# A change to a kernel

A Trainium2 kernel in raw Bass. Each change is traced through the code before it is run; then its result is given, and at the end why.

## The inputs

From the reference program:

~~~python
kernel_name = 'mk_rec_standalone_d1_rec_r8_1b6151'
~~~

The reference program's inputs, by name, type and shape:

~~~text
r_user_dense: float32 [1024, 25]
r_user_id: int32 [1024]
r_item_id: int32 [1024]
r_item_category: int32 [1024]
r_item_dur_bkt: int32 [1024]
r_item_dense: float32 [1024, 3]
r_history_seq: int32 [1024, 200]
L0_rec_user_W: float32 [25000, 64]
L0_rec_item_W: float32 [62500, 64]
L0_rec_cat_W: float32 [1000, 16]
L0_rec_dur_W: float32 [20, 8]
L0_rec_hist_W: float32 [62501, 64]
L0_rec_aW0: float32 [256, 64]
L0_rec_ab0: float32 [64]
L0_rec_aW1: float32 [64, 32]
L0_rec_ab1: float32 [32]
L0_rec_aW2: float32 [32, 1]
L0_rec_ab2: float32 [1]
L0_rec_mW0: float32 [244, 256]
L0_rec_mb0: float32 [256]
L0_rec_mW1: float32 [256, 128]
L0_rec_mb1: float32 [128]
L0_rec_mW2: float32 [128, 1]
L0_rec_mb2: float32 [1]
~~~

## The kernel

This version passes the check below. Parts that the changes do not touch are left out, as marked.

~~~python
from contextlib import ExitStack
import concourse.bass as bass
from concourse import mybir
ACT = mybir.ActivationFunctionType
ALU = mybir.AluOpType
AX = mybir.AxisListType
F32 = mybir.dt.float32
I32 = mybir.dt.int32
U32 = mybir.dt.uint32
def build_recommender(
    nc, user_dense, user_id, item_id, item_category, item_dur_bkt, item_dense, history_seq,
    user_W, item_W, cat_W, dur_W, hist_W, aW0, ab0, aW1, ab1, aW2, ab2,
    mW0, mb0, mW1, mb1, mW2, mb2, out,
):
    P = 128
    BATCH, HISTORY = history_seq.shape
    TILES = BATCH // P
    D = hist_W.shape[1]
    LAST = hist_W.shape[0] - 1
    LAST_KEY = float(-LAST)
    A0, A1 = aW0.shape[1], aW1.shape[1]
    UNIT = 8
    SLOTS = 2
    HALF = UNIT // 2
    N = HALF * P
    BLOCK = SLOTS * UNIT
    BLOCKS = -(-HISTORY // BLOCK)
    COLS = BLOCKS * BLOCK
    HEAD = 4
    LEAST = (HEAD - 1) * BLOCK
    WHOLE = HEAD - 2
    PARTIAL_START = WHOLE * BLOCK
    PARTIAL_UNITS = (HEAD - WHOLE) * SLOTS
    PARTIAL_COLUMNS = PARTIAL_UNITS * UNIT
    REST_START = HEAD * BLOCK
    C_DIM, DUR_DIM = cat_W.shape[1], dur_W.shape[1]
# ... lines 37 to 43 stand in the diff
    X_HI = D + DENSE
    CD_AT = -(-X_HI // 32) * 32
    CD = C_DIM + DUR_DIM
    X_K = CD_AT + CD
    ACT_COUNTS = 3
    AHEAD = 2
    CAT_CHUNKS = -(-cat_W.shape[0] // P)
    CHUNKS = CAT_CHUNKS + 1
# ... lines 52 to 54 left out
    UNITS = HEAD * SLOTS
# ... lines 56 to 62 left out
    with ctx:
        def sb(name, shape, dt=F32):
            return ctx.enter_context(nc.sbuf_tensor(name, shape, dt))
        def bank(name):
            return ctx.enter_context(nc.psum_tensor(name, [P, N], F32))
        def sem(name):
            return ctx.enter_context(nc.semaphore(name))
        def slot_sems(name):
            return [sem(f"{name}_{s}") for s in range(SLOTS)]
        ids = sb("ids", [P, 4, TILES], I32)
# ... lines 73 to 79 stand in the diff
        unsorted = sb("unsorted", [P, HISTORY])
        top = sb("top", [P, SLOTS, UNIT])
        keys_sorted = sb("keys_sorted", [P, TILES + 2, COLS])
        index_head = sb("index_head", [P, HEAD, BLOCK], U32)
        index_rest = sb("index_rest", [P, BLOCK], U32)
        index_rest_sorted = sb("index_rest_sorted", [P, 2, COLS - REST_START], U32)
# ... lines 86 to 94 stand in the diff
        tile_starts = sb("tile_starts", [P, TILES + AHEAD + 1])
        order_keys = sb("order_keys", [P, TILES])
# ... lines 97 to 100 left out
        rank = sb("rank", [P, TILES])
        rank_in = sb("rank_in", [P, TILES + AHEAD + 1, TILES])
# ... lines 103 to 109 stand in the diff
        back_values = sb("back_values", [P, TILES, TILES])
        back_below = sb("back_below", [P, TILES])
        own_most = sb("own_most", [1, TILES], I32)
        needed = sb("needed", [1, TILES + 3], I32)
# ... lines 114 to 141 left out
        last_score = sb("last_score", [P, TILES])
# ... lines 143 to 149 left out
        fixed = sb("fixed", [P, BLOCK], I32)
        fixed_scores = sb("fixed_scores", [P, BLOCK])
        neg_max = sb("neg_max", [P, 1])
        weighted = sb("weighted", [P, D + 1, E_COLS])
# ... lines 154 to 160 stand in the diff
        row_numbers = sb("row_numbers", [P, CAT_CHUNKS])
        cd_rows = sb("cd_rows", [P, CHUNKS, CD])
        ids_diagonal = sb("ids_diagonal", [P, 2, P])
        one_hot = sb("one_hot", [P, CHUNKS, P])
        xT_hi = sb("xT_hi", [X_K, (TILES + AHEAD) * P])
# ... lines 166 to 168 left out
        neg_mbias2 = sb("neg_mbias2", [P, 1])
# ... lines 170 to 172 left out
        hist_flat = hist[:, :, :, :].rearrange("p u c d -> p (u c d)")
        signs = hist_flat[:, 0:TILES * HISTORY].rearrange("p (t c) -> p t c", t=TILES)
# ... lines 175 to 181 stand in the diff
        p_xT = [p_misc[:, 0:P], p_misc[:, P:2 * P]]
# ... lines 183 to 192 stand in the diff
        history_loaded = sem("history_loaded")
        attention_weights_loaded = sem("attention_weights_loaded")
# ... lines 195 to 200 left out
        numbers_step = sem("numbers_step")
# ... lines 202 to 206 left out
        beaten_summed = sem("beaten_summed")
# ... lines 208 to 219 stand in the diff
        places_ready = sem("places_ready")
        last_scores_ready = sem("last_scores_ready")
        fold_step = sem("fold_step")
        cleared = sem("cleared")
# ... lines 224 to 233 left out
        landed = [slot_sems(f"landed_{v}") for v in range(HEAD)]
        landed_rest = [slot_sems(f"landed_rest_{b}") for b in range(2)]
        rest_pooled = sem("rest_pooled")
# ... lines 237 to 242 stand in the diff
        pool_passed = sem("pool_passed")
# ... lines 244 to 252 left out
        scored = slot_sems("scored")
        last_step = sem("last_step")
        sort_step = sem("sort_step")
        dve_passed = sem("dve_passed")
        block_sorted = sem("block_sorted")
# ... lines 258 to 265 left out
        x_taken = sem("x_taken")
# ... lines 267 to 273 left out
        cd_copied = sem("cd_copied")
# ... lines 275 to 281 left out
        z_ready = sem("z_ready")
# ... lines 283 to 380 left out
        def _(pool):
# ... lines 382 to 385 left out
            nc.gpsimd.affine_select(out=identity[:, :], in_=identity[:, :], compare_op=ALU.not_equal, fill=1.0,
                                    base=0, pattern=[[-1, P]], channel_multiplier=1).then_inc(identity_step, 1)
            nc.gpsimd.memset(cd_rows[:, :, :], 0.0)
# ... lines 389 to 397 stand in the diff
            for t in range(TILES):
                pool.indirect_dma_start(
                    features[:, t, F_USER:F_USER + D], None, user_W,
                    bass.IndirectOffsetOnAxis(ap=ids_clamped[:, 1, t:t + 1], axis=0),
                ).then_inc(users_landed, 16)
            pool.wait_ge(ids_step, 2)
            for t in range(TILES):
                pool.indirect_dma_start(
# ... lines 406 to 416 stand in the diff
                        hist[:, unit, k, :], None, hist_W,
                        bass.IndirectOffsetOnAxis(ap=index[:, k:k + 1], axis=0),
                    ).then_inc(semaphore, 16)
            rest_count = pool.alloc_register("pool_rest_count")
# ... lines 421 to 438 stand in the diff
                    v, s = WHOLE + u // SLOTS, u % SLOTS
                    if start % BLOCK == 0:
                        pool.wait_ge(index_ready[v], t + 1)
                        pool.sem_inc(pool_passed, 1)
# ... lines 443 to 447 left out
                with pool.If(columns > PARTIAL_START):
                    pool.wait_ge(partial_pooled, t + 1)
                    pool.sem_inc(pool_passed, 1)
                    gather_columns(0)
                    with pool.If(columns > REST_START):
                        with pool.Fori(0, REST_PAIRS) as pair:
                            for b in range(2):
                                with pool.If(columns > pair * (2 * BLOCK) + (HEAD + b) * BLOCK):
# ... lines 456 to 458 left out
                                    pool.sem_inc(pool_passed, 1)
                                    for s in range(SLOTS):
# ... lines 461 to 471 stand in the diff
                act.dma_start(ids[:, n, :], per_row(table_ids)).then_inc(ids_loaded, 16)
# ... lines 473 to 483 stand in the diff
                last = nc.scalar.activation(wins[:, 1, j, :], p_order[1][:, :], ACT.Sign, bias=order_bias[:, j:j + 1],
# ... lines 485 to 490 stand in the diff
            act.wait_ge(last_l0, 1)
# ... lines 492 to 496 left out
            nc.scalar.activation(neg_mbias2[:, :], mbias2[:, :], ACT.Copy, scale=-1.0).then_inc(sigmoid_step, 1)
            act.wait_ge(needed_ready, 1)
            base = act.alloc_register("act_blocks")
# ... lines 500 to 513 left out
            def act_unit(g, s):
                act.wait_ge(layer0_done[s], g)
                act.wait_ge(transposed[s], g + 1)
                nc.scalar.activation(histT[:, s, :], p_T[:, :], ACT.Copy).then_inc(copied[s], 1)
# ... lines 518 to 522 left out
            def take_x(u, taken, first):
                if not first:
                    act.wait_ge(small_taken, taken)
# ... lines 526 to 534 stand in the diff
                    ins = nc.scalar.activation(ids_diagonal[:, n, :], identity[:, :], ACT.Copy, scale=small(place))
                ins.then_inc(diagonals_ready, 1)
            def copy_xT(u):
# ... lines 538 to 541 left out
                nc.scalar.activation(xT_hi[0:X_HI, at], p_xT[1][0:X_HI, :], ACT.Copy).then_inc(xT_copied, 1)
            def copy_cd(u):
# ... lines 544 to 546 left out
                nc.scalar.activation(xT_hi[CD_AT:X_K, at], p_cd, ACT.Copy).then_inc(cd_copied, 1)
            def copy_pool(t):
                act.wait_ge(pool_transposed, t + 2)
                nc.scalar.activation(poolT[:, :], p_poolT, ACT.Copy).then_inc(pool_copied, 1)
# ... lines 551 to 566 left out
            def prepare_xT(t):
                copy_pool(t)
                with act.If(t < TILES - AHEAD):
                    copy_xT(t + AHEAD)
# ... lines 571 to 616 left out
        def _(pe):
# ... lines 618 to 621 left out
            for h in range(2):
                for k in range(HALF):
                    j = h * HALF + k
# ... lines 625 to 639 stand in the diff
                    last = nc.tensor.transpose(p_items[c][0:D, k * P:(k + 1) * P], features[:, c * HALF + k, 0:D], identity[:, :])
                last.then_inc(items_transposed, 1)
            pe.wait_ge(fold_step, 4)
            pe.wait_ge(itemT_copied, 2)
            for h in range(2):
                last = nc.tensor.matmul(p_h1[h * A0:(h + 1) * A0, 0:1], w_hist[0:D, 0:A0], last_column[:, :],
                                        start=True, stop=True)
            last.then_inc(last_bias_summed, 1)
            pe.wait_ge(fold_step, 5)
            for h in range(2):
                last = nc.tensor.matmul(p_h0[h * A0:(h + 1) * A0, :], w_last[:, :], natural_itemT[:, h * N:(h + 1) * N],
                                        start=True, stop=True)
            last.then_inc(last_l0, 1)
# ... lines 653 to 658 stand in the diff
            last.then_inc(last_l2, 1)
            pe.wait_ge(last_scored, 1)
            pe.wait_ge(mlp_loaded, MLP_LOADS)
            pe.wait_ge(needed_ready, 1)
            base = pe.alloc_register("pe_blocks")
# ... lines 664 to 669 left out
            def layer2(s, g):
                pe.wait_ge(scored[s], g)
                pe.wait_ge(relu1_done[s], g + 1)
                for k in range(HALF):
                    last = nc.tensor.matmul(p_score[:, s * UNIT + 2 * k:s * UNIT + 2 * k + 2],
                                            h1[:, s, k * P:(k + 1) * P], w2[:, :], start=True, stop=True)
# ... lines 676 to 682 stand in the diff
                    last = nc.tensor.transpose(p_T[:, k * P:(k + 1) * P],
                                               hist[:, unit, 2 * k:2 * k + 2, :].rearrange("p c d -> p (c d)"), identity[:, :])
                last.then_inc(transposed[s], 1)
                layer1(1 - s, g)
                pe.wait_ge(relu0_done[1 - s], g + s)
                pe.sem_inc(pe_passed, 1)
# ... lines 689 to 705 stand in the diff
                pe.wait_ge(diagonals_ready, u + 1)
                pe.sem_inc(pe_passed, 1)
                nc.tensor.transpose(p_xT[0], x_now[:, 0:2 * D], identity[:, :])
                nc.tensor.transpose(p_xT[1][0:X_HI, :], x_now[:, 2 * D:2 * D + X_HI], identity[:, :])
                for n in range(2):
                    last = nc.tensor.matmul(p_ids[:, n * P:(n + 1) * P], ones[:, :], ids_diagonal[:, n, :],
                                            start=True, stop=True)
                last.then_inc(x_transposed, 1)
            def sum_cd(u):
                pe.wait_ge(one_hot_ready, u + 1)
                pe.sem_inc(pe_passed, 1)
                for c in range(CHUNKS):
                    last = nc.tensor.matmul(p_cd, cd_rows[:, c, :], one_hot[:, c, :], start=(c == 0), stop=(c == CHUNKS - 1))
                last.then_inc(cd_summed, 1)
# ... lines 720 to 726 left out
            def transpose_pool(t):
                pe.wait_ge(z_ready, t + 1)
# ... lines 729 to 731 left out
            def sum_m0(t):
                pe.wait_ge(pool_copied, t + 1)
                for m in range(M0 // P):
                    last = nc.tensor.matmul(p_m0[:, m * P:(m + 1) * P], mw0_pool[:, m * P:(m + 1) * P], poolT[:, :],
                                            start=False, stop=m == M0 // P - 1)
                last.then_inc(m0_summed, 1)
            def sum_m1(t):
                pe.wait_ge(m0_ready, t + 1)
                for m in range(M0 // P):
                    last = nc.tensor.matmul(p_m1, mw1[:, m, :], m0[:, m, :], start=(m == 0), stop=(m == M0 // P - 1))
                last.then_inc(m1_summed, 1)
# ... lines 743 to 757 stand in the diff
            def prepare_cd(t):
                with pe.If(t < TILES - AHEAD):
                    sum_cd(t + AHEAD)
                sum_m1(t)
# ... lines 762 to 776 stand in the diff
            transpose_x(1)
            pe.wait_ge(cd_copied, 1)
            sum_cd(1)
            start_m0(0)
            with pe.Fori(0, TILES) as t:
                columns = columns_of(pe, t + 1)
                before = pe.snap(base, min_val=1, max_val=TILES * BLOCKS + 1)
# ... lines 784 to 790 stand in the diff
                for s in range(SLOTS):
                    pe_unit(t, before + 1, s, WHOLE * SLOTS + s, rows_ready[s], t + 1)
                    steps[1, s](t)
# ... lines 794 to 825 left out
        def _(dve):
# ... lines 827 to 834 left out
            nc.vector.memset(last_row[:, D:], 1.0).then_inc(cleared, 1)
            nc.vector.memset(w_hist[:, :], 0.0).then_inc(weights_cleared, 1)
            nc.vector.memset(w_product[:, :], 0.0).then_inc(weights_cleared, 1)
            def clamp_ids(tables, step):
                for n, table, _ in tables:
                    last = nc.vector.tensor_scalar(ids_f[:, n, :], ids[:, n, :], 0.0, float(table.shape[0]), ALU.is_lt, ALU.mult)
                last.then_inc(clamp_step, 1)
                dve.wait_ge(clamp_step, step + 1)
                for n, table, _ in tables:
                    last = nc.vector.tensor_tensor(ids_f[:, n, :], ids_f[:, n, :], ids[:, n, :], ALU.add)
                last.then_inc(clamp_step, 1)
                dve.wait_ge(clamp_step, step + 2)
                for n, table, destination in tables:
                    last = nc.vector.tensor_scalar(destination, ids_f[:, n, :], 0.0, float(table.shape[0] - 1), ALU.max, ALU.min)
                return last
            dve.wait_ge(user_ids_loaded, 16)
# ... lines 851 to 861 stand in the diff
            dve.wait_ge(history_loaded, 16)
            for t in range(ACT_COUNTS, TILES):
                last = nc.vector.tensor_scalar(signs[:, t, :], history[:, t, :], float(LAST), 0.0, ALU.is_lt, ALU.add,
                                               accum_out=counts[:, t:t + 1])
            last.then_inc(counts_step, 1)
            dve.wait_ge(signs_summed, 1)
# ... lines 868 to 874 stand in the diff
            dve.wait_ge(ids_loaded, 16 * 3)
            clamp_ids([(2, cat_W, features[:, :, F_SMALL + CATEGORY]), (3, dur_W, features[:, :, F_SMALL + DURATION]),
                       (0, item_W, ids_clamped[:, 0, :])], 2).then_inc(ids_step, 1)
            dve.wait_ge(order_transposed[0], 1)
            for j in range(TILES):
                last = nc.vector.tensor_scalar(wins[:, 0, j, :], p_order[0][:, :], order_keys[:, j:j + 1], 0.0, ALU.is_gt, ALU.add,
                                               accum_out=beaten[:, j:j + 1])
            last.then_inc(rank_step, 1)
            dve.wait_ge(rank_step, 1)
            dve.wait_ge(beaten_summed, 1)
            nc.vector.scalar_tensor_tensor(out=rank[:, :], in0=beaten_signs[:, :], scalar=0.5, in1=beaten[:, :],
                                           op0=ALU.mult, op1=ALU.add).then_inc(rank_step, 1)
            dve.wait_ge(rank_step, 2)
            tile_by_place = [P, TILES + AHEAD + 1, TILES]
            nc.vector.tensor_tensor(rank_in[:, :, :], rank[:, :].unsqueeze(1).broadcast_to(tile_by_place),
# ... lines 890 to 932 stand in the diff
                nc.vector.tensor_copy(last_count[:, slot], last_sum[:, :])
                nc.vector.tensor_scalar(no_last[:, :], last_sum[:, :], 0.5, NO_MAX, ALU.is_lt, ALU.mult)
                nc.vector.scalar_tensor_tensor(out=with_last[:, :], in0=last_sum[:, :], scalar=0.5, in1=row_scores[:, slot],
                                               op0=ALU.is_gt, op1=ALU.mult).then_inc(last_step, 1)
                dve.wait_ge(last_step, u * 3 + 2)
                dve.sem_inc(dve_passed, 1)
                nc.vector.tensor_tensor(max_start[:, slot], with_last[:, :], no_last[:, :], ALU.add).then_inc(last_step, 1)
                dve.wait_ge(last_step, u * 3 + 3)
                dve.sem_inc(dve_passed, 1)
            def take_small(u):
# ... lines 943 to 950 stand in the diff
                                        ALU.is_equal).then_inc(small_taken, 1)
                dve.wait_ge(small_taken, u + 1)
                dve.sem_inc(dve_passed, 1)
            def mark_ids(u):
# ... lines 955 to 957 left out
                dve.sem_inc(dve_passed, 1)
                nc.vector.tensor_tensor(one_hot[:, 0:CAT_CHUNKS, :], p_ids[:, 0:P].unsqueeze(1).broadcast_to([P, CAT_CHUNKS, P]),
                                        row_numbers[:, :].unsqueeze(2).broadcast_to([P, CAT_CHUNKS, P]), ALU.is_equal)
                nc.vector.tensor_tensor(one_hot[:, CAT_CHUNKS, :], p_ids[:, P:2 * P], row_numbers[:, 0:1].broadcast_to([P, P]),
                                        ALU.is_equal).then_inc(one_hot_ready, 1)
            def mark_rows(u):
                slot = slice(u, u + 1) if isinstance(u, int) else bass.ds(u, 1)
                dve.wait_ge(features_summed, u)
                dve.sem_inc(dve_passed, 1)
                nc.vector.tensor_copy(p_rank.unsqueeze(1), rank_in[:, slot, :]).then_inc(rank_passed, 1)
                dve.wait_ge(rank_passed, u - (AHEAD - 1))
                dve.sem_inc(dve_passed, 1)
# ... lines 970 to 976 stand in the diff
                    dve.sem_inc(dve_passed, 1)
# ... lines 978 to 999 stand in the diff
                nc.vector.tensor_tensor(corner, corner, wd[h * D:(h + 1) * D, :], ALU.add).then_inc(fold_step, 1)
            for h in range(2):
                nc.vector.tensor_tensor(w_item[:, h * A0:(h + 1) * A0], wb[:, :], wd[0:D, :],
                                        ALU.subtract).then_inc(fold_step, 1)
            dve.wait_ge(fold_step, 4)
            nc.vector.scalar_tensor_tensor(out=w_last[:, :], in0=w_product[0:D, 0:A0], scalar=last_column[:, :],
                                           in1=w_item[:, 0:A0], op0=ALU.mult, op1=ALU.add).then_inc(fold_step, 1)
# ... lines 1007 to 1013 left out
            nc.vector.tensor_tensor(b_last[:, :], p_h1[:, 0:1], b0[:, :], ALU.add).then_inc(fold_step, 1)
# ... lines 1015 to 1044 left out
            FLASH_STEPS = 4
# ... lines 1046 to 1093 left out
            def finish_tile(t):
# ... lines 1095 to 1097 left out
                dve.sem_inc(dve_passed, 1)
                nc.vector.tensor_scalar(x_pool[:, :], pooled[:, 0:D], inv_sum[:, :], None, ALU.mult).then_inc(history_pooled, 1)
            def dve_unit(t, g, s, between):
                dve.wait_ge(copied[s], g + 1)
                nc.vector.tensor_tensor(
                    productT[:, s, :].rearrange("p (k b) -> p k b", k=HALF), p_T[:, :].rearrange("p (k b) -> p k b", k=HALF),
                    itemT[:, bass.ds(t * P, P)].unsqueeze(1).broadcast_to([2 * D, HALF, P]), ALU.mult).then_inc(product_ready[s], 1)
# ... lines 1105 to 1108 left out
            with dve.Fori(0, TILES) as t:
                columns, columns_next = (dve.snap(register, min_val=0, max_val=HISTORY) for register in columns_at)
                before = dve.snap(base, min_val=1, max_val=(TILES - 1) * BLOCKS + 1)
                sorted_before = dve.snap(before + blocks_of(columns))
# ... lines 1113 to 1119 stand in the diff
                    with dve.If(t < TILES - 1):
                        index_head_block(t + 1, 0, sorted_before)
                        sort_block(t + 1, 1, sorted_before + 1)
# ... lines 1123 to 1246 left out
~~~

## The check

Each version is built for the chip and then run in the instruction-level simulator with its race detector on. The run must end, and the outputs must be finite and agree with the reference within bounds. A version can fail by a data race, a semaphore race, a deadlock, NaN or inf, wrong values, a read of memory that it has not written, or a refusal by the build. The simulator fills memory that was never written with NaN and refuses most reads of bytes that still belong to an earlier tile.

## Change 1, to the kernel above

~~~diff
--- before.py
+++ after.py
@@ -37,7 +37,7 @@
     UD, ID = user_dense.shape[1], item_dense.shape[1]
     DENSE = UD + ID
     F_USER, F_DENSE, F_SMALL = D, 2 * D, 2 * D + DENSE
-    SMALL = ("category", "duration", "last_score", "row", "partition", "place")
+    SMALL = ("category", "duration", "last_score", "partition", "place")
     F_DIM = F_SMALL + len(SMALL)
     X_SMALL = F_SMALL + D
     M0, M1 = mW0.shape[1], mW1.shape[1]
@@ -73,7 +73,9 @@
         ids_f = sb("ids_f", [P, 4, TILES])
         ids_clamped = sb("ids_clamped", [P, 2, TILES], U32)
         history = sb("history", [P, TILES, HISTORY], I32)
-        record = sb("record", [P, HISTORY], I32)
+        record = sb("record", [P, TILES + AHEAD, HISTORY])
+        wraps = sb("wraps", [P, HISTORY])
+        is_zero = sb("is_zero", [P, HISTORY])
         wrapped = sb("wrapped", [P, HISTORY])
         is_rest = sb("is_rest", [P, HISTORY])
         last_sum = sb("last_sum", [P, 1])
@@ -86,9 +88,9 @@
         sign_bias = sb("sign_bias", [P, 1])
         sign_sums = sb("sign_sums", [P, ACT_COUNTS])
         counts = sb("counts", [P, TILES])
-        numbers_i = sb("numbers_i", [P, 4, TILES], I32)
-        numbers = sb("numbers", [P, 4, TILES])
-        places, row_numbers_here, partitions_here = numbers[:, 0, :], numbers[:, 1, :], numbers[:, 2, 0:1]
+        numbers_i = sb("numbers_i", [P, 3, TILES], I32)
+        numbers = sb("numbers", [P, 3, TILES])
+        places, rows_below = numbers[:, 0, :], numbers[:, 2, :]
         across_i = sb("across_i", [P, P], I32)
         across = sb("across", [P, P])
         tile_starts_i = sb("tile_starts_i", [P, TILES + AHEAD + 1], I32)
@@ -103,7 +105,6 @@
         first_rows = sb("first_rows", [P, TILES, TILES])
         first_counts = sb("first_counts", [P, TILES])
         row_one_hot = sb("row_one_hot", [P, 2, TILES, P])
-        record_rows = sb("record_rows", [P, AHEAD], U32)
         row_scores = sb("row_scores", [P, TILES + AHEAD])
         back_rows = sb("back_rows", [P, TILES + AHEAD, P])
         back_places = sb("back_places", [P, TILES + AHEAD, TILES])
@@ -154,7 +155,7 @@
         pooled = sb("pooled", [P, D + 1])
         inv_sum = sb("inv_sum", [P, 1])
         x_pool = sb("x_pool", [P, D])
-        features = sb("features", [P, TILES, F_DIM])
+        features = sb("features", [P, TILES, F_DIM + HISTORY])
         x_now = sb("x_now", [P, X_SMALL + len(SMALL)])
         ones = sb("ones", [P, P])
         row_numbers_i = sb("row_numbers_i", [P, CAT_CHUNKS], I32)
@@ -175,7 +176,7 @@
         natural_itemT = histT[0:D, :, :].rearrange("d s n -> d (s n)")
         def small(n):
             return x_now[:, X_SMALL + n:X_SMALL + n + 1]
-        CATEGORY, DURATION, LAST_SCORE, ROW, PARTITION, PLACE = range(len(SMALL))
+        CATEGORY, DURATION, LAST_SCORE, PARTITION, PLACE = range(len(SMALL))
         p_T, p_h0, p_h1 = bank("p_T"), bank("p_h0"), bank("p_h1")
         p_score, p_e = bank("p_score"), bank("p_e")
         p_misc, p_misc2, p_m0 = bank("p_misc"), bank("p_misc2"), bank("p_m0")
@@ -183,10 +184,10 @@
         p_ids = p_misc[:, 2 * P:4 * P]
         p_poolT, p_m1 = p_misc2[0:D, 0:P], p_misc2[:, P:2 * P]
         p_cd, p_z = p_misc2[CD_AT:CD_AT + CD, 0:P], p_misc2[:, 2 * P:2 * P + 1]
-        p_features = p_misc2[:, 2 * P + 32:2 * P + 32 + F_DIM]
+        p_features = p_score[:, SLOTS * UNIT:SLOTS * UNIT + F_DIM + HISTORY]
         p_rank = p_e[:, N - TILES:N]
         p_order = [p_h0, p_h1]
-        p_row = [p_misc[:, 0:1], p_misc2[:, 0:1]]
+        p_records = [p_features[:, F_DIM:], p_e[:, 0:HISTORY]]
         p_items = [p_T, p_h0]
         user_ids_loaded = sem("user_ids_loaded")
         ids_loaded = sem("ids_loaded")
@@ -208,12 +209,13 @@
         rank_step = sem("rank_step")
         rank_passed = sem("rank_passed")
         row_marked = sem("row_marked")
-        row_found = sem("row_found")
-        row_ready = sem("row_ready")
+        first_marked = sem("first_marked")
+        history_copied = sem("history_copied")
+        records_summed = sem("records_summed")
+        needed_summed = sem("needed_summed")
         needed_ready = sem("needed_ready")
         first_summed = sem("first_summed")
-        record_landed = sem("record_landed")
-        record_taken = sem("record_taken")
+        record_copied = sem("record_copied")
         keys_made = sem("keys_made")
         items_landed = sem("items_landed")
         users_landed = sem("users_landed")
@@ -237,6 +239,7 @@
         block_pooled = [sem(f"block_pooled_{v}") for v in range(WHOLE)]
         partial_pooled = sem("partial_pooled")
         index_ready = [sem(f"index_ready_{v}") for v in range(HEAD)]
+        index_first_ready = sem("index_first_ready")
         rest_index_ready = sem("rest_index_ready")
         rows_ready = [sem(f"rows_ready_{u}") for u in range(PARTIAL_UNITS)]
         pe_passed = sem("pe_passed")
@@ -389,9 +392,8 @@
             nc.gpsimd.memset(mw0_hi[:, :], 0.0).then_inc(mlp_cleared, 1)
             nc.gpsimd.iota(row_numbers_i[:, :], pattern=[[P, CAT_CHUNKS]], base=0, channel_multiplier=1).then_inc(numbers_step, 1)
             nc.gpsimd.iota(numbers_i[:, 0, :], pattern=[[1, TILES]], base=0, channel_multiplier=0).then_inc(numbers_step, 1)
-            nc.gpsimd.iota(numbers_i[:, 1, :], pattern=[[1, TILES]], base=0, channel_multiplier=TILES).then_inc(numbers_step, 1)
-            nc.gpsimd.iota(numbers_i[:, 2, :], pattern=[[0, TILES]], base=0, channel_multiplier=1).then_inc(numbers_step, 1)
-            nc.gpsimd.iota(numbers_i[:, 3, :], pattern=[[-1, TILES]], base=BATCH - 1, channel_multiplier=-TILES).then_inc(numbers_step, 1)
+            nc.gpsimd.iota(numbers_i[:, 1, :], pattern=[[0, TILES]], base=0, channel_multiplier=1).then_inc(numbers_step, 1)
+            nc.gpsimd.iota(numbers_i[:, 2, :], pattern=[[-1, TILES]], base=BATCH - 1, channel_multiplier=-TILES).then_inc(numbers_step, 1)
             nc.gpsimd.iota(across_i[:, :], pattern=[[1, P]], base=0, channel_multiplier=0).then_inc(numbers_step, 1)
             nc.gpsimd.iota(tile_starts_i[:, :], pattern=[[P, TILES + AHEAD + 1]], base=-(N // 2), channel_multiplier=0).then_inc(numbers_step, 1)
             pool.wait_ge(ids_step, 1)
@@ -406,11 +408,6 @@
                     features[:, t, 0:D], None, item_W,
                     bass.IndirectOffsetOnAxis(ap=ids_clamped[:, 0, t:t + 1], axis=0),
                 ).then_inc(items_landed, 16)
-            def gather_record(slot):
-                pool.indirect_dma_start(
-                    record[:, :], None, history_seq,
-                    bass.IndirectOffsetOnAxis(ap=record_rows[:, slot:slot + 1], axis=0),
-                ).then_inc(record_landed, 16)
             def gather(unit, columns, index, semaphore):
                 for k in columns:
                     pool.indirect_dma_start(
@@ -421,18 +418,13 @@
             pool.reg_mov(rest_count, 0)
             pool.wait_ge(hist_cleared, 1)
             pool.wait_ge(needed_ready, 1)
-            pool.wait_ge(row_ready, 1)
-            gather_record(0)
-            pool.wait_ge(row_ready, 2)
-            pool.wait_ge(record_taken, 1)
-            gather_record(1)
             with pool.Fori(0, TILES) as t:
                 columns = own_columns_of(pool, t)
                 def gather_whole(v):
-                    pool.wait_ge(index_ready[v], t + 1)
                     pool.wait_ge(block_pooled[v], t + 1)
-                    pool.sem_inc(pool_passed, 1)
                     for s in range(SLOTS):
+                        pool.wait_ge(index_first_ready if (v, s) == (0, 0) else index_ready[v], t + 1)
+                        pool.sem_inc(pool_passed, 1)
                         gather(v * SLOTS + s, range(UNIT), index_head[:, v, s * UNIT:(s + 1) * UNIT], landed[v][s])
                 def gather_columns(start):
                     u, k = divmod(start, UNIT)
@@ -461,11 +453,6 @@
                                         gather(UNITS + b * SLOTS + s, range(UNIT), index_rest[:, s * UNIT:(s + 1) * UNIT],
                                                landed_rest[b][s])
                 gather_whole(1)
-                with pool.If(t < TILES - AHEAD):
-                    pool.wait_ge(row_ready, t + (AHEAD + 1))
-                    pool.wait_ge(record_taken, t + AHEAD)
-                    pool.sem_inc(pool_passed, 1)
-                    gather_record(0)
         @block.scalar
         def _(act):
             for n, table_ids in ((0, item_id), (2, item_category), (3, item_dur_bkt)):
@@ -473,11 +460,13 @@
             for counted in (*copied, *relu0_done, *relu1_done, *scored, z_ready):
                 act.sem_inc(counted, 1)
             act.wait_ge(cleared, 1)
+            nc.scalar.activation(neg_mbias2[:, :], sign_bias[:, :], ACT.Sign)
             act.wait_ge(history_loaded, 16)
             for t in range(ACT_COUNTS):
                 last = nc.scalar.activation(signs[:, t, :], history[:, t, :], ACT.Sign, scale=-1.0, bias=sign_bias[:, :],
                                             accum_out=sign_sums[:, t:t + 1])
             last.then_inc(signs_summed, 1)
+            nc.scalar.activation(features[:, :, F_DIM:], history[:, :, :], ACT.Copy, scale=-1.0).then_inc(history_copied, 1)
             act.wait_ge(order_ready, 2)
             act.wait_ge(order_transposed[1], 1)
             for j in range(TILES):
@@ -485,6 +474,8 @@
                                             accum_out=beaten_signs[:, j:j + 1])
             last.then_inc(beaten_summed, 1)
             act.wait_ge(beaten_summed, 1)
+            act.wait_ge(records_summed, 2)
+            nc.scalar.activation(record[:, 1, :], p_records[1], ACT.Copy).then_inc(record_copied, 1)
             act.wait_ge(attention_weights_loaded, ATTENTION_LOADS)
             act.wait_ge(items_transposed, 2)
             nc.scalar.activation(natural_itemT[:, N:2 * N], p_items[1][0:D, :], ACT.Copy).then_inc(itemT_copied, 1)
@@ -526,9 +517,11 @@
                     act.wait_ge(x_transposed, taken)
                 act.wait_ge(features_summed, taken + 1)
                 act.sem_inc(act_passed, 1)
+                if not isinstance(u, int):
+                    nc.scalar.activation(record[:, bass.ds(u, 1), :], p_features[:, F_DIM:].unsqueeze(1), ACT.Copy).then_inc(record_copied, 1)
                 nc.scalar.activation(x_now[:, 0:2 * D].rearrange("p (n d) -> p n d", n=2),
                                      p_features[:, 0:D].unsqueeze(1).broadcast_to([P, 2, D]), ACT.Copy)
-                nc.scalar.activation(x_now[:, 2 * D:], p_features[:, D:], ACT.Copy).then_inc(x_taken, 1)
+                nc.scalar.activation(x_now[:, 2 * D:], p_features[:, D:F_DIM], ACT.Copy).then_inc(x_taken, 1)
                 act.wait_ge(x_taken, taken + 1)
                 act.sem_inc(act_passed, 1)
                 for n, place in enumerate((CATEGORY, DURATION)):
@@ -625,15 +618,19 @@
                     last = nc.tensor.transpose(p_order[h][:, k * P:(k + 1) * P],
                                                order_keys[:, j:j + 1].broadcast_to([P, P]), identity[:, :])
                 last.then_inc(order_transposed[h], 1)
-            pe.wait_ge(places_ready, 1)
+            pe.wait_ge(history_copied, 1)
             for slot in range(AHEAD):
-                pe.wait_ge(row_marked, slot + 1)
                 for j in range(TILES):
-                    last = nc.tensor.matmul(p_row[slot], row_one_hot[:, slot, j, :], features[:, j, F_SMALL + ROW:F_SMALL + ROW + 1],
+                    if slot == 0 and j == 0:
+                        pe.wait_ge(first_marked, 1)
+                    elif j == (HALF if slot == 0 else 0):
+                        pe.wait_ge(row_marked, slot + 1)
+                    last = nc.tensor.matmul(p_records[slot], row_one_hot[:, slot, j, :], features[:, j, F_DIM:],
                                             start=j == 0, stop=j == TILES - 1)
-                last.then_inc(row_found, 1)
-            pe.wait_ge(first_summed, 1)
-            nc.tensor.matmul(p_m0[0:1, 0:TILES], ones[:, 0:1], first_counts[:, :], start=True, stop=True).then_inc(row_found, 1)
+                last.then_inc(records_summed, 1)
+                if slot == 0:
+                    pe.wait_ge(first_summed, 1)
+                    nc.tensor.matmul(p_m0[0:1, 0:TILES], ones[:, 0:1], first_counts[:, :], start=True, stop=True).then_inc(needed_summed, 1)
             pe.wait_ge(items_landed, 16 * TILES)
             for c in range(2):
                 for k in range(HALF):
@@ -653,6 +650,7 @@
             pe.wait_ge(last_relu0, 1)
             nc.tensor.matmul(p_h1[0:2 * A1, :], w1[:, :], h0[:, 1, :], start=True, stop=True).then_inc(last_l1, 1)
             pe.wait_ge(last_relu1, 1)
+            pe.wait_ge(keys_made, 4)
             for k in range(HALF):
                 last = nc.tensor.matmul(p_score[:, k:UNIT:HALF], h1[:, 1, k * P:(k + 1) * P], w2[:, :],
                                         start=True, stop=True)
@@ -676,7 +674,7 @@
                 last.then_inc(layer2_done[s], 1)
             late_blocks = pe.alloc_register("pe_late_blocks")
             pe.reg_mov(late_blocks, 0)
-            def pe_unit(t, g, s, unit, rows_landed, count):
+            def pe_unit(t, g, s, unit, rows_landed, count, scores_free=None):
                 pe.wait_ge(product_ready[1 - s], g + s)
                 pe.wait_ge(rows_landed, count)
                 for k in range(HALF):
@@ -689,17 +687,19 @@
                 nc.tensor.matmul(p_h0[:, :].rearrange("p (k b) -> p k b", k=HALF), w_item[:, :],
                                  itemT[0:D, bass.ds(t * P, P)].unsqueeze(1).broadcast_to([D, HALF, P]),
                                  start=True, stop=False)
+                if scores_free is not None:
+                    scores_free()
                 layer2(1 - s, g)
                 pe.wait_ge(copied[s], g + 1)
                 nc.tensor.matmul(p_h0[:, :], w_hist[:, :], histT[:, s, :], start=False, stop=False)
                 pe.wait_ge(product_ready[s], g + 1)
                 nc.tensor.matmul(p_h0[:, :], w_product[:, :], productT[:, s, :],
                                  start=False, stop=True).then_inc(layer0_done[s], 1)
-            def sum_features(u, taken, slot):
+            def sum_features(u, taken, slot, width):
                 pe.wait_ge(row_marked, taken + 1)
                 pe.sem_inc(pe_passed, 1)
                 for j in range(TILES):
-                    last = nc.tensor.matmul(p_features, row_one_hot[:, slot, j, :], features[:, j, :],
+                    last = nc.tensor.matmul(p_features[:, 0:width], row_one_hot[:, slot, j, :], features[:, j, 0:width],
                                             start=j == 0, stop=j == TILES - 1)
                 last.then_inc(features_summed, 1)
             def transpose_x(u):
@@ -743,15 +743,15 @@
             def sum_m2(t):
                 pe.wait_ge(m1_ready, t + 1)
                 nc.tensor.matmul(p_z, m1[:, :], mw2[:, :], start=True, stop=True).then_inc(m2_summed, 1)
-            def prepare_features(t):
+            def prepare_features(t, g):
                 with pe.If(t < TILES - AHEAD):
-                    pe.wait_ge(z_ready, t + 1)
-                    pe.wait_ge(cd_copied, t + AHEAD)
-                    sum_features(t + AHEAD, t + AHEAD, 0)
-            def prepare_xT(t):
+                    pe.wait_ge(scored[1], g + 1)
+                    sum_features(t + AHEAD, t + AHEAD, 0, F_DIM + HISTORY)
+            def take_scores_back(t):
                 with pe.If(t < TILES - AHEAD):
                     pe.wait_ge(x_taken, t + (AHEAD + 1))
                     pe.sem_inc(pe_passed, 1)
+            def prepare_xT(t):
                 transpose_pool(t)
                 with pe.If(t < TILES - AHEAD):
                     transpose_x(t + AHEAD)
@@ -762,15 +762,14 @@
             def begin_m0(t):
                 sum_m2(t)
                 start_m0(t)
-            steps = {(0, 0): prepare_features, (0, 1): prepare_xT, (1, 0): sum_m0, (1, 1): prepare_cd, (2, 0): begin_m0}
+            steps = {(0, 1): prepare_xT, (1, 0): sum_m0, (1, 1): prepare_cd, (2, 0): begin_m0}
             pe.wait_ge(users_landed, 16 * TILES)
             pe.wait_ge(last_scores_ready, 1)
-            pe.wait_ge(row_ready, AHEAD)
             pe.wait_ge(needed_ready, 1)
-            sum_features(0, 0, 0)
+            sum_features(0, 0, 0, F_DIM)
             transpose_x(0)
             pe.wait_ge(x_taken, 1)
-            sum_features(1, 1, 1)
+            sum_features(1, 1, 1, F_DIM)
             pe.wait_ge(x_taken, 2)
             sum_cd(0)
             pe.wait_ge(xT_copied, 1)
@@ -784,7 +783,10 @@
                 whole = pe.snap(t * (16 * UNIT) + 16 * UNIT)
                 def whole_block(g, v, n):
                     for s in range(SLOTS):
-                        pe_unit(t, g, s, v * SLOTS + s, landed[v][s], whole)
+                        pe_unit(t, g, s, v * SLOTS + s, landed[v][s], whole,
+                                (lambda: take_scores_back(t)) if (n, s) == (0, 1) else None)
+                        if (n, s) == (0, 0):
+                            prepare_features(t, g)
                         if (n, s) in steps:
                             steps[n, s](t)
                 whole_block(before, 0, 0)
@@ -851,11 +853,11 @@
             clamp_ids([(1, user_W, ids_clamped[:, 1, :])], 0).then_inc(ids_step, 1)
             nc.vector.memset(needed[:, 0:TILES + 1], 0)
             nc.vector.memset(needed[:, TILES + 1:TILES + 3], LEAST)
-            dve.wait_ge(numbers_step, 7)
+            dve.wait_ge(numbers_step, 6)
             nc.vector.tensor_copy(row_numbers[:, :], row_numbers_i[:, :])
             nc.vector.tensor_copy(across[:, :], across_i[:, :])
             nc.vector.tensor_copy(tile_starts[:, :], tile_starts_i[:, :])
-            for n, place in ((0, PLACE), (1, ROW), (2, PARTITION)):
+            for n, place in ((0, PLACE), (1, PARTITION)):
                 nc.vector.tensor_copy(features[:, :, F_SMALL + place], numbers_i[:, n, :])
             nc.vector.tensor_copy(numbers[:, :, :], numbers_i[:, :, :]).then_inc(places_ready, 1)
             nc.vector.memset(hist_flat[:, TILES * HISTORY:UNITS * UNIT * D], 0.0).then_inc(hist_cleared, 1)
@@ -868,7 +870,7 @@
             nc.vector.tensor_scalar(counts[:, 0:ACT_COUNTS], sign_sums[:, :], 0.5, 0.5 * HISTORY, ALU.mult, ALU.add).then_inc(counts_step, 1)
             dve.wait_ge(counts_step, 2)
             dve.wait_ge(places_ready, 1)
-            nc.vector.scalar_tensor_tensor(out=order_keys[:, :], in0=counts[:, :], scalar=float(BATCH), in1=numbers[:, 3, :],
+            nc.vector.scalar_tensor_tensor(out=order_keys[:, :], in0=counts[:, :], scalar=float(BATCH), in1=rows_below,
                                            op0=ALU.mult, op1=ALU.add).then_inc(order_ready, 1)
             dve.wait_ge(order_ready, 1)
             nc.vector.tensor_scalar(order_bias[:, :], order_keys[:, :], -1.0, -0.5, ALU.mult, ALU.add).then_inc(order_ready, 1)
@@ -890,43 +892,42 @@
                                     tile_starts[:, :].unsqueeze(2).broadcast_to(tile_by_place), ALU.subtract).then_inc(rank_step, 1)
             dve.wait_ge(rank_step, 3)
             place_by_row = [P, TILES, P]
-            for slot in range(AHEAD):
-                nc.vector.tensor_tensor(row_one_hot[:, slot, :, :], across[:, :].unsqueeze(1).broadcast_to(place_by_row),
-                                        rank_in[:, slot, :].unsqueeze(2).broadcast_to(place_by_row),
-                                        ALU.is_equal).then_inc(row_marked, 1)
+            def mark_places(slot, places_here, marked):
+                half = [P, places_here.stop - places_here.start, P]
+                nc.vector.tensor_tensor(row_one_hot[:, slot, places_here, :], across[:, :].unsqueeze(1).broadcast_to(half),
+                                        rank_in[:, slot, places_here].unsqueeze(2).broadcast_to(half),
+                                        ALU.is_equal).then_inc(marked, 1)
+            mark_places(0, slice(0, HALF), first_marked)
+            mark_places(0, slice(HALF, TILES), row_marked)
             nc.vector.scalar_tensor_tensor(out=first_rows[:, :, :], in0=rank_in[:, 0:TILES, :], scalar=0.0,
                                            in1=counts[:, :].unsqueeze(1).broadcast_to([P, TILES, TILES]),
                                            op0=ALU.is_equal, op1=ALU.mult).then_inc(rank_step, 1)
             dve.wait_ge(rank_step, 4)
             nc.vector.tensor_reduce(first_counts[:, :], first_rows[:, :, :], op=ALU.add, axis=AX.X).then_inc(first_summed, 1)
-            for slot in range(AHEAD):
-                dve.wait_ge(row_found, slot + 1)
-                nc.vector.tensor_copy(record_rows[:, slot:slot + 1], p_row[slot]).then_inc(row_ready, 1)
-            dve.wait_ge(row_found, AHEAD + 1)
-            nc.vector.tensor_copy(own_most[:, :], p_m0[0:1, 0:TILES])
-            nc.vector.tensor_scalar(needed[:, 1:TILES + 1], p_m0[0:1, 0:TILES], float(LEAST), None, ALU.max).then_inc(needed_ready, 1)
-            dve.wait_ge(needed_ready, 1)
-            nc.vector.memset(xT_hi[X_HI // 32 * 32:CD_AT, :], 0.0).then_inc(cleared, 1)
+            mark_places(1, slice(0, TILES), row_marked)
+            def put_needed():
+                dve.wait_ge(needed_summed, 1)
+                nc.vector.tensor_copy(own_most[:, :], p_m0[0:1, 0:TILES])
+                nc.vector.tensor_scalar(needed[:, 1:TILES + 1], p_m0[0:1, 0:TILES], float(LEAST), None, ALU.max).then_inc(needed_ready, 1)
             KEY_STEPS = 4
-            def make_keys(u):
-                dve.wait_ge(record_landed, u * 16 + 16)
-                dve.sem_inc(dve_passed, 1)
-                nc.vector.tensor_scalar(wrapped[:, :], record[:, :], 0.0, float(LAST + 1), ALU.is_lt, ALU.mult).then_inc(keys_made, 1)
+            def make_keys(u, negated, between=None):
+                nc.vector.tensor_scalar(wraps[:, :], negated, 0.0, -float(LAST + 1), ALU.is_gt, ALU.mult).then_inc(keys_made, 1)
+                nc.vector.tensor_scalar(is_zero[:, :], negated, 0.0, None, ALU.is_equal).then_inc(keys_made, 1)
+                if between is not None:
+                    between()
                 dve.wait_ge(keys_made, u * KEY_STEPS + 1)
                 dve.sem_inc(dve_passed, 1)
-                nc.vector.tensor_tensor(wrapped[:, :], wrapped[:, :], record[:, :], ALU.add).then_inc(keys_made, 1)
-                dve.wait_ge(keys_made, u * KEY_STEPS + 2)
-                dve.sem_inc(dve_passed, 1)
-                nc.vector.tensor_scalar(wrapped[:, :], wrapped[:, :], 0.0, float(LAST), ALU.max, ALU.min).then_inc(keys_made, 1)
+                nc.vector.scalar_tensor_tensor(out=wrapped[:, :], in0=negated, scalar=LAST_KEY, in1=wraps[:, :],
+                                               op0=ALU.max, op1=ALU.add).then_inc(keys_made, 1)
                 dve.wait_ge(keys_made, u * KEY_STEPS + 3)
                 dve.sem_inc(dve_passed, 1)
-                nc.vector.scalar_tensor_tensor(out=unsorted[:, :], in0=record[:, :], scalar=0.0, in1=wrapped[:, :],
-                                               op0=ALU.is_equal, op1=ALU.subtract).then_inc(keys_made, 1)
+                nc.vector.scalar_tensor_tensor(out=unsorted[:, :], in0=wrapped[:, :], scalar=0.0, in1=is_zero[:, :],
+                                               op0=ALU.min, op1=ALU.add).then_inc(keys_made, 1)
                 dve.wait_ge(keys_made, u * KEY_STEPS + 4)
-                dve.sem_inc(record_taken, 1)
+                dve.sem_inc(dve_passed, 1)
             def make_start(u):
                 slot = slice(u, u + 1) if isinstance(u, int) else bass.ds(u, 1)
-                nc.vector.tensor_scalar(is_rest[:, :], wrapped[:, :], float(LAST), 0.0, ALU.is_ge, ALU.add,
+                nc.vector.tensor_scalar(is_rest[:, :], wrapped[:, :], LAST_KEY, 0.0, ALU.is_le, ALU.add,
                                         accum_out=last_sum[:, :]).then_inc(last_step, 1)
                 dve.wait_ge(last_step, u * 3 + 1)
                 dve.sem_inc(dve_passed, 1)
@@ -943,8 +944,6 @@
                 slot = slice(u, u + 1) if isinstance(u, int) else bass.ds(u, 1)
                 dve.wait_ge(x_taken, u + 1)
                 dve.sem_inc(dve_passed, 1)
-                if not isinstance(u, int):
-                    nc.vector.tensor_copy(record_rows[:, 0:1], small(ROW)).then_inc(row_ready, 1)
                 nc.vector.tensor_copy(row_scores[:, slot], small(LAST_SCORE))
                 nc.vector.tensor_scalar(back_rows[:, slot, :], across[:, :].unsqueeze(1), small(PARTITION), None, ALU.is_equal)
                 nc.vector.tensor_scalar(back_places[:, slot, :], places.unsqueeze(1), small(PLACE), None,
@@ -970,7 +969,7 @@
                 nc.vector.tensor_tensor(row_one_hot[:, 0, :, :], across[:, :].unsqueeze(1).broadcast_to(place_by_row),
                                         p_rank.unsqueeze(2).broadcast_to(place_by_row), ALU.is_equal).then_inc(row_marked, 1)
             found = top[:, :, :].rearrange("p s c -> p (s c)")
-            def sort_block(t, v, sorted_before):
+            def sort_block(t, v, sorted_before, first_found=None):
                 dve.wait_ge(block_sorted, sorted_before)
                 for s in range(SLOTS):
                     dve.wait_ge(sort_step, sorted_before * 4 + 2 * s)
@@ -978,22 +977,32 @@
                     nc.vector.max(out=top[:, s, :], in_=unsorted[:, :]).then_inc(sort_step, 1)
                     dve.wait_ge(sort_step, sorted_before * 4 + 2 * s + 1)
                     dve.sem_inc(dve_passed, 1)
+                    if s == 0 and first_found is not None:
+                        first_found()
                     nc.vector.match_replace(out=unsorted[:, :], in_to_replace=top[:, s, :], in_values=unsorted[:, :],
                                             imm_value=LAST_KEY).then_inc(sort_step, 1)
                 kept = nc.vector.tensor_copy(keys_sorted[:, bass.ds(t + 1, 1), bass.ds(v * BLOCK, BLOCK)], found.unsqueeze(1))
                 if isinstance(v, int):
                     kept.then_inc(block_sorted, 1)
+            def index_keys(destination, keys, done):
+                nc.vector.tensor_scalar(destination, keys, -1.0, 0.0, ALU.mult, ALU.max).then_inc(done, 1)
             def index_head_block(t, v, sorted_before):
                 dve.wait_ge(block_sorted, sorted_before + 1)
                 dve.sem_inc(dve_passed, 1)
-                nc.vector.tensor_scalar(index_head[:, v, :].unsqueeze(1), keys_sorted[:, bass.ds(t + 1, 1), v * BLOCK:(v + 1) * BLOCK],
-                                        -1.0, 0.0, ALU.mult, ALU.max).then_inc(index_ready[v], 1)
+                for s in range(SLOTS):
+                    index_keys(index_head[:, v, s * UNIT:(s + 1) * UNIT].unsqueeze(1),
+                               keys_sorted[:, bass.ds(t + 1, 1), v * BLOCK + s * UNIT:v * BLOCK + (s + 1) * UNIT],
+                               index_first_ready if (v, s) == (0, 0) else index_ready[v])
             def index_rest_block(t, v):
                 nc.vector.tensor_scalar(index_rest_sorted[:, bass.ds(t & 1, 1), bass.ds((v - HEAD) * BLOCK, BLOCK)]
                                         .rearrange("p a c -> p (a c)"), found, -1.0, 0.0, ALU.mult, ALU.max).then_inc(block_sorted, 1)
-            make_keys(0)
-            sort_block(0, 0, 1)
-            index_head_block(0, 0, 1)
+            dve.wait_ge(records_summed, 1)
+            make_keys(0, p_records[0], put_needed)
+            sort_block(0, 0, 1, lambda: index_keys(index_head[:, 0, 0:UNIT], top[:, 0, :], index_first_ready))
+            dve.wait_ge(index_first_ready, 1)
+            dve.wait_ge(block_sorted, 2)
+            index_keys(index_head[:, 0, UNIT:].unsqueeze(1), keys_sorted[:, 1:2, UNIT:BLOCK], index_ready[0])
+            nc.vector.memset(xT_hi[X_HI // 32 * 32:CD_AT, :], 0.0).then_inc(cleared, 1)
             dve.wait_ge(attention_weights_loaded, ATTENTION_LOADS)
             for h in range(2):
                 corner = w_hist[h * D:(h + 1) * D, h * A0:(h + 1) * A0]
@@ -1113,7 +1122,8 @@
                 def begin_next():
                     with dve.If(t < TILES - 1):
                         dve.wait_ge(sort_step, sorted_before * 4)
-                        make_keys(t + 1)
+                        dve.wait_ge(record_copied, t + 1)
+                        make_keys(t + 1, record[:, bass.ds(t + 1, 1), :].rearrange("p a c -> p (a c)"))
                         make_start(t + 1)
                         sort_block(t + 1, 0, sorted_before)
                 def sort_second():
~~~

### Trace

1. Hunks in order.
 - SMALL loses "row". `record` becomes [P, TILES+2, HISTORY] F32, and `wraps` and `is_zero` are new.
 - `numbers` shrinks to 3 rows and `record_rows` goes. `features` widens by HISTORY.
 - `p_features` moves into bank p_score at column 16. `p_records` sits in p_score and p_e.
 - Semaphores: row_found, row_ready, record_landed and record_taken go. first_marked, history_copied, records_summed, needed_summed, record_copied and index_first_ready come.
 - Pool: one iota fewer, record gathers removed, `gather_whole` waits per slot.
 - ScalarE: a Sign warm-up, a negated history copy, and record copies.
 - PE: one-hot matmuls for records, a keys_made wait, `scores_free`, and `sum_features` in p_score.
 - VectorE: `mark_places`, new `make_keys`, `put_needed`, `index_keys`, `index_head_block` in two halves, and the xT_hi memset moved.

2. Iota counts: row_numbers_i, three of numbers_i, across_i and tile_starts_i make 6, matching `wait_ge(numbers_step, 6)`. PARTITION is row 1 and `rows_below` is row 2, base BATCH-1, step -TILES per partition. Each consumer shown names the right row.

3. Are the key values still right? For h=-1, negated=1, wraps=-(LAST+1), and `max` then `add` gives -LAST. For h=LAST+5, max clips to -LAST. For h=0, wrapped=0 and is_zero=1 give 1, as the old is_equal minus wrapped did. For h below -(LAST+1) the sum is positive and `ALU.min` with 0 gives 0. `is_le LAST_KEY` matches the old `is_ge LAST`. The values agree.

4. keys_made: wraps brings 1, is_zero 2, the clip 3, unsorted 4. The waits are 4u+1, 4u+3 and 4u+4, all met by VectorE's own ordered increments. Operands: `negated` may lie in PSUM, but each instruction has one PSUM tensor, which the Trainium skill allows (at most one tensor input from PSUM). Legal.

5. Setup marks: first_marked 1, row_marked 1, then 2 for slot 1. PE waits first_marked at j=0, row_marked 1 at j=4 and 2 for slot 1. In-loop `sum_features(t+2)` waits t+3. These agree. history_copied precedes all reads of `features[:, j, F_DIM:]`.

6. p_score bank at setup: VectorE reads p_records[0] until keys_made 4. PE's next write there, last_l2, follows `pe.wait_ge(keys_made, 4)`. `sum_features(0)` follows last_scored, and `sum_features(1)` follows x_taken 1. p_records[1] in p_e is read by ScalarE before its itemT copy, and PE waits `itemT_copied, 2`, so that read is finished before later p_e use. Ordered.

7. p_score bank in the loop, t=0, g=1: layer2(1,1) writes, then `pe.wait_ge(scored[1], g + 1)` waits 2 before sum_features(2). ScalarE copies record[2] and x_now, bringing x_taken to 3. PE waits `t + (AHEAD + 1)` = 3 before layer2(0,1). The write of scores and the read of features are kept apart. Where ScalarE calls `take_x` is left out, so a cycle there cannot be shown either way.

8. record_copied: 1 from setup (record[1]), 2 from take_x(2). VectorE at t=0 waits 1 for record[1], at t=1 waits 2 for record[2], and at t=6 waits 7 for record[7]. These match.

9. The removed `dve.wait_ge(needed_ready, 1)`: `put_needed` is issued before the keys_made 3 increment, and VectorE waits for that and for 4 before leaving `make_keys`. The skill calls VectorE's queue strict FIFO, so `needed` is complete by then. The moved xT_hi memset waits on nothing that depends on cleared 2.

10. Index semaphores. Does each tile still give index_ready[v] one increment? The old `index_head_block` had one tensor_scalar with one `then_inc(index_ready[v], 1)`. The new body runs `for s in range(SLOTS)`, with increment target `index_first_ready if (v, s) == (0, 0) else index_ready[v]`.
 - v=0: s=0 to index_first_ready, s=1 to index_ready[0]: one each per tile. The setup calls give the same counts.
 - v=1, 2, 3: both halves increment index_ready[v], so 2 per tile.

11. Consumers: `gather_whole(1)` waits `index_ready[v], t + 1` for s=0 and again for s=1. `gather_columns` waits `index_ready[v], t + 1` only where `start % BLOCK == 0`. None of these counts doubled.
 - t=0, v=1: after the first half the semaphore is 1, and both waits (1) pass. By this count alone, VectorE's second write of index_head[:, 1, 8:16], which the s=1 gather reads, need not have finished.
 - t=0, v=2: the wait of 1 at column 32 covers only index_head[:, 2, 0:8]. The unit at column 40 has no index wait shown.
 - t=1, v=1: the semaphore is already 2 from tile 0, so `wait 2` alone does not hold Pool for either half of tile 1.
 - t=7: the wait is 8, reached after tile 3.

12. Could another wait order them? At t=0 a wait on index_ready[2] could cover v=1's second half if it comes first. It cannot cover its own second half, and at t=1 its wait of 2 is also stale. block_pooled[v] says earlier rows were consumed, not that new indices exist. index_first_ready t+1 covers only block 0. The calls with v from 1 to 3 are left out, but `index_head_block` is the only printed writer of index_head for those blocks, and index_ready[1..3] is what Pool waits on.

13. The increments all come from VectorE in order, so the semaphore itself is not raced. What is unordered is VectorE's write of index_head against the Pool indirect DMA's read of it. If timing were unlucky, stale rows or unwritten indices would follow, but the detector needs only the missing order.

14. Ranking: the setup path, key arithmetic and bank sharing hold on the printed lines. ScalarE's hidden placement leaves a small chance of a hang. The doubled increments on index_ready[2..3] against waits of t+1 leave SBUF accesses unordered at the first tile. The forecast is a data race on index_head.

Verdict before the run: it fails with a data race (chance of passing: 6 in 100).

### Result

The version failed with a data race.

~~~text
RaceCondition: Single-core race (core 0)
READ(index_head) without proper synchronization with prior op WRITE(index_head) which is DVE instruction #87, but this READ is only synchronized with DVE instructions through #86.
Prior Instruction I-2121 : DVE TensorScalarPtr out=[dt.uint32@index_head_set+40:[[64, 128], [1, 8]]] in=[dt.float32@keys_sorted_set+248:[[2080, 128], [1, 8]], -1, 0] op0=AluOpType.mult reverse0=False op1=AluOpType.max reverse1=False apply_transpose=False is_tensor_scalar_addr=False is_scalar_tensor_tensor=False is_tensor_tensor_scan=False negate_second_output=False  update:S[index_ready_2]++1
Current Instruction I-589 :  PL DMACopy out=[dt.float32@hist_set+2560:[[6144, 128], [1, 64]]] in=[dt.float32@in_L0_rec_hist_W_set:[[64, 62501], [1, 64]], dt.uint32@index_head_set+40:[[64, 128], [1, 1]], R[Pool_last_index_587]] queue=qPoolDynamic mode=Copy oob_is_err=True cce_op=AluOpType.bypass single_packet=False ant_dge_precooked=False  update:S[landed_2_1]+=16
~~~

## Trying a fix

Step 11 found it: `index_head_set+40` is block 2, columns 8 to 15. DVE write #87 brings `index_ready_2` to 2, while Pool's wait of 1 covers only #86. Blocks 1 to 3 are to get one increment per tile again, after the whole block; block 0's split is sound.

~~~diff
--- before.py
+++ after.py
@@ -990,8 +990,8 @@
                 dve.wait_ge(block_sorted, sorted_before + 1)
                 dve.sem_inc(dve_passed, 1)
-                for s in range(SLOTS):
-                    index_keys(index_head[:, v, s * UNIT:(s + 1) * UNIT].unsqueeze(1),
-                               keys_sorted[:, bass.ds(t + 1, 1), v * BLOCK + s * UNIT:v * BLOCK + (s + 1) * UNIT],
-                               index_first_ready if (v, s) == (0, 0) else index_ready[v])
+                parts = ((0, UNIT, index_first_ready), (UNIT, BLOCK, index_ready[0])) if v == 0 else ((0, BLOCK, index_ready[v]),)
+                for start, end, done in parts:
+                    index_keys(index_head[:, v, start:end].unsqueeze(1),
+                               keys_sorted[:, bass.ds(t + 1, 1), v * BLOCK + start:v * BLOCK + end], done)
             def index_rest_block(t, v):
                 nc.vector.tensor_scalar(index_rest_sorted[:, bass.ds(t & 1, 1), bass.ds((v - HEAD) * BLOCK, BLOCK)]
~~~

Blocks 1 to 3 again have one write and one increment per tile, so a Pool wait of `t + 1` covers all 16 columns, for both slots of block 1 and for the units of blocks 2 and 3. Block 0 keeps two semaphores, each raised once per tile. No space is added. The remaining risk is a fault that this race hid, chiefly in the sharing of `p_score` with left-out ScalarE and VectorE lines. Chance of passing: 82 in 100.

The patched version passed the check.

The run confirms that one write and one increment per tile leave no race on blocks 1 to 3, and that no fault hid behind it in the simulator; the patched version was not run on a chip. The patch cures the fault. It gives up the half-block split for those blocks, so block 1's wait on `index_ready[1]` again covers all 16 indices; block 0 keeps the split. No other printed place needs the same mend.

## Why change 1 failed

The deciding rule is that a wait for t+1 orders a read after the writes up to those whose increments make up that count, and not after a later write. It is read from the printed waits and increments, and the message confirms it at t=0.

Before the change one `tensor_scalar` wrote all 16 indices of a block and gave one increment per tile, so the single wait covered the whole block.

A run on a chip could go wrong too: the Trainium skill's overview page has engines run in parallel, synchronised only through semaphores, so the gather could take stale or unwritten row indices.

The trace in hindsight. Steps 10 and 11 decided it, and they hold for block 2 at t=0; step 11 even named the unit at column 40, the one in the message. Steps 7 and 12 leaned on left-out lines, ScalarE's call of `take_x` and the calls with v from 1 to 3. The message settles v=2. The patched version's pass in the simulator shows no hang from the `p_score` handshake there. The stale waits at t=1 and t=7 were not shown by a run. Step 6 puts the end of VectorE's reads of `p_records[0]` one instruction too late: the last instruction that reads `negated` brings `keys_made` to 3, and PE's wait for 4 covers it.

To carry over. When one producing instruction is split and more than one part increments the old semaphore, recount that semaphore per trip and compare it with every consumer's threshold, including consumers that wait only once for the whole block.
